# A change to a kernel

A Trainium2 kernel in raw Bass. Each change is traced through the code before it is run; then its result is given, and at the end why.

## The inputs

From the reference program:

~~~python
kernel_name = 'mk_adaln_d1_jaxref_r2_58bae6'
_drawn_inputs = setup_inputs
def setup_inputs(seed: int=0):
    np.random.seed(seed)
    _w = jnp.asarray
    def _L0_attn_setup():
        import jax, jax.numpy as jnp
        import numpy as np
        B, T, D, H = (4, 512, 512, 16)
        key = jax.random.key(seed)
        ks = jax.random.split(key, 7)
        x = jax.random.normal(ks[0], (B, T, D), dtype=jnp.float32)
        scale = 0.02
        Wq = jax.random.normal(ks[1], (D, D), dtype=jnp.float32) * scale
        Wk = jax.random.normal(ks[2], (D, D), dtype=jnp.float32) * scale
        Wv = jax.random.normal(ks[3], (D, D), dtype=jnp.float32) * scale
        bq = jax.random.normal(ks[4], (D,), dtype=jnp.float32) * scale
        bk = jax.random.normal(ks[5], (D,), dtype=jnp.float32) * scale
        bv = jax.random.normal(ks[6], (D,), dtype=jnp.float32) * scale
        temperature = jnp.ones((H, 1, 1), dtype=jnp.float32)
        return {'x': x, 'Wq': Wq, 'bq': bq, 'Wk': Wk, 'bk': bk, 'Wv': Wv, 'bv': bv, 'temperature': temperature}
    _L0_attn_in = _L0_attn_setup()
    def _L0_ffn_setup():
        import jax, jax.numpy as jnp
        import numpy as np
        CAPACITY_FACTOR = 0.5
        key = jax.random.key(seed)
        ks = jax.random.split(key, 5)
        B, S, D, F = (4, 2048, 512, 2048)
        scale_in = 1.0 / np.sqrt(D)
        scale_ff = 1.0 / np.sqrt(F)
        return {'hidden_states': jax.random.normal(ks[0], (B, S, D), dtype=jnp.float32), 'w_router': jax.random.normal(ks[1], (D,), dtype=jnp.float32) * scale_in, 'W1': jax.random.normal(ks[2], (D, F), dtype=jnp.float32) * scale_in, 'b1': jnp.zeros((F,), dtype=jnp.float32), 'W2': jax.random.normal(ks[3], (F, D), dtype=jnp.float32) * scale_ff, 'b2': jnp.zeros((D,), dtype=jnp.float32)}
    _L0_ffn_in = _L0_ffn_setup()
    _L0_c = _w((lambda *s: np.random.randn(*s).astype(np.float32) * 0.05)(8, 512))
    _L0_wmod = _w((lambda *s: np.random.randn(*s).astype(np.float32) * 0.05)(512, 6 * 512) * 512 ** (-0.5))
    _d = {'L0_attn_x': _L0_attn_in['x'], 'L0_attn_Wq': _L0_attn_in['Wq'], 'L0_attn_bq': _L0_attn_in['bq'], 'L0_attn_Wk': _L0_attn_in['Wk'], 'L0_attn_bk': _L0_attn_in['bk'], 'L0_attn_Wv': _L0_attn_in['Wv'], 'L0_attn_bv': _L0_attn_in['bv'], 'L0_attn_temperature': _L0_attn_in['temperature'], 'L0_ffn_w_router': _L0_ffn_in['w_router'], 'L0_ffn_W1': _L0_ffn_in['W1'], 'L0_ffn_b1': _L0_ffn_in['b1'], 'L0_ffn_W2': _L0_ffn_in['W2'], 'L0_ffn_b2': _L0_ffn_in['b2'], 'L0_c': _L0_c, 'L0_wmod': _L0_wmod}
    _x0 = _d['L0_attn_x']
    _d['L0_attn_x'] = jax.random.normal(jax.random.fold_in(jax.random.key(seed), 1), (8, 1024, 512), dtype=_x0.dtype)
    del _x0
    return _d
def setup_inputs(seed=0):
    import zlib
    import numpy as np
    out = dict(_drawn_inputs(seed))
    spreads = {'L0_attn_temperature': (1.0, 0.6), 'L0_ffn_b1': (0.0, 0.8), 'L0_ffn_b2': (0.0, 0.711)}
    factors = {'L0_attn_Wq': 6.634,
     'L0_attn_bq': 8.0,
     'L0_attn_Wk': 7.442,
     'L0_attn_bk': 8.0,
     'L0_attn_Wv': 7.631,
     'L0_attn_bv': 8.0}
    for name, (base, spread) in spreads.items():
        noise = np.random.default_rng([zlib.crc32(name.encode()), seed]).standard_normal(out[name].shape)
        drawn = base * np.exp(spread * noise) if base else spread * noise
        out[name] = jnp.asarray(drawn.astype(out[name].dtype))
    for name, factor in factors.items():
        out[name] = (out[name] * factor).astype(out[name].dtype)
    return out
~~~

## The kernel

This version passes the check below. Parts that the changes do not touch are left out, as marked.

~~~python
from contextlib import ExitStack
import concourse.bass as bass
from concourse import mybir
P = 128
B, T, D = 8, 1024, 512
H = 16
DH = D // H
F = 2048
KEEP = T // 2
CC = D // P
FC = F // P
HG = P // DH
TG = HG * DH * 2
SUBS = 2
PAIRS = SUBS * (T // P)
GB = T // TG
NG = B * GB
NQ = T // P
WS = 64.0
EPS = 1e-5
SLOTS = 3
PROBS = 8
BIG = 1.0e6
GATE_MIN = 0.25
TB = T // P
# ... lines 26 to 28 left out
AX = mybir.AxisListType
F32 = mybir.dt.float32
# ... lines 31 to 43 stand in the diff
        self.tok_i = sb("tok_i", [P, B * TB], I32)
        self.e_neg = sb("e_neg", [P, B * TB])
        self.tokens = sb("tokens", [P, B * TB, 2])
        self.tok8 = sb("tok8", [P, TB, 2])
        self.cmp_out = sb("cmp_out", [P, T], BF16)
        self.tie_out = sb("tie_out", [P, P], BF16)
        self.before = sb("before", [P, TB])
# ... lines 51 to 65 left out
    own = t * P
# ... lines 67 to 71 left out
    own = t * P
# ... lines 73 to 96 left out
def block_phases(nc, x, w_qkv, b_qkv, temperature, w_router, w_ffn, c, w_mod, out, h_rows, mod_rows, sel_rows, score_rows, r):
    scores = r.scores
# ... lines 99 to 103 left out
    x_g = x.rearrange("b (g s h d t) c -> (b g) h t d s c", g=GB, s=SUBS, h=2, t=2)
    out_g = out.rearrange("b (g s h d t) c -> (b g) h t d s c", g=GB, s=SUBS, h=2, t=2)
    h_g = h_rows.rearrange("(n s h d t) c -> n h t d s c", n=NG, s=SUBS, h=2, t=2)
    with ExitStack() as ctx:
        def sb(name, shape, dt):
            return ctx.enter_context(nc.sbuf_tensor(name, shape, dt))
        def pb(name, shape):
            return ctx.enter_context(nc.psum_tensor(name, shape, F32))
        def sem(name):
            return ctx.enter_context(nc.semaphore(name))
        W_LEN, H_LEN, S_LEN, KV_LEN = 2 * CC * D, 2 * CC * 2 * P, 2 * HG * 2 * D, 4 * D
        room1 = sb("room1", [P, 2 * CC * F], F16)
        room2 = sb("room2", [P, 2 * FC * D], F16)
# ... lines 117 to 119 left out
        ident = sb("ident", [P, P], F32)
        bq_col = sb("bq_col", [P, CC], F32)
        k_bias = sb("k_bias", [P, GB, D], F32)
        v_bias = sb("v_bias", [P, D], F32)
        router_row = sb("router_row", [P, D], F32)
        temp_all = sb("temp_all", [P, H], F32)
        temp_col = sb("temp_col", [P, GB], F32)
        tempw_col = sb("tempw_col", [P, GB], F32)
        mod_table = sb("mod_table", [P, B + 1, 2 * CC], F32)
        mod_now = sb("mod_now", [P, 2 * CC], F32)
# ... lines 130 to 132 left out
        xt = [room3[:, (i + 1) // 2, 2 * ((i + 1) % 2):2 * ((i + 1) % 2) + 2, :] for i in range(3)] + [sb("xt3", [P, SUBS, D], F32)]
# ... lines 134 to 140 left out
        k16, v16 = (room2[:, S_LEN + i * KV_LEN:S_LEN + (i + 1) * KV_LEN].rearrange("p (a n) -> p a n", a=2) for i in range(2))
        hT32 = room2[:, S_LEN + 2 * KV_LEN:S_LEN + 3 * KV_LEN].bitcast(F32).rearrange("p (c n) -> p c n", c=CC)
        kv32 = [room2[:, S_LEN + 3 * KV_LEN + i * 2 * D:S_LEN + 3 * KV_LEN + (i + 1) * 2 * D].bitcast(F32) for i in range(2)]
        stacks = [room2[:, 0:S_LEN].rearrange("p (k h n) -> p k h n", k=2, h=HG), sb("stacks1", [P, 2, HG, 2 * D], F16)]
        qT = [sb(f"qT{i}", [P, CC, 2 * P], F32) for i in range(2)]
        qn = sb("qn", [P, 2, 2, 2, DH], F32)
        probs = sb("probs", [P, PROBS, T], F32)
# ... lines 148 to 153 left out
        var2 = sb("var2", [P, SUBS], F32)
        nmean2 = sb("nmean2", [P, SUBS], F32)
        rstd2 = sb("rstd2", [P, SUBS], F32)
        hbuf = sb("hbuf", [P, 2, SUBS, D], F32)
        base = sb("base", [P, 2, SUBS, D], F32)
# ... lines 159 to 169 stand in the diff
        w1_16 = room1[:].rearrange("p (z c n) -> p z c n", z=2, c=CC)
        w2_16 = room2[:].rearrange("p (z f n) -> p z f n", z=2, f=FC)
# ... lines 172 to 198 left out
        s_s8 = sem("s_s8")
# ... lines 200 to 215 left out
        s_out = [sem(f"s_out{i}") for i in range(2)]
        s_c = sem("s_c")
# ... lines 218 to 224 stand in the diff
        s_modst = sem("s_modst")
        s_stk = [[[sem(f"s_stk{k}{i}{s}") for s in range(SUBS)] for i in range(2)] for k in range(2)]
# ... lines 227 to 230 left out
        s_v = sem("s_v")
        s_wsplit = sem("s_wsplit")
        s_ce = sem("s_ce")
# ... lines 234 to 247 stand in the diff
        s_agg1 = sem("s_agg1")
# ... lines 249 to 255 left out
        kv_pe = sem("kv_pe")
        kv_evac = sem("kv_evac")
        kv_bias = sem("kv_bias")
        kv_hi = sem("kv_hi")
        kv_split = sem("kv_split")
# ... lines 261 to 272 left out
        s_dot = sem("s_dot")
        s_var2 = sem("s_var2")
        s_r2 = sem("s_r2")
        s_xh2 = sem("s_xh2")
# ... lines 277 to 288 stand in the diff
        LAG = 4
        def ring_at(p, h2):
            u = 2 * p + h2
# ... lines 292 to 303 left out
        LAST = B - 1
# ... lines 305 to 313 left out
        def n_of(bb, par, per, off):
# ... lines 315 to 355 stand in the diff
                sp.wait_ge(kv_split, split_count)
                for hq in heads:
                    for blk in range(P // DH):
                        sp.dma_start(stacks[m_par][DH * blk:DH * (blk + 1), k, hq, :],
                                     src[DH * hq:DH * (hq + 1), parts[blk], :]).then_inc(s_stk[k][m_par][hq // 2], 16)
            def store_rows(n, par):
                for h2 in range(2):
                    for t in range(2):
                        at = DH * (2 * h2 + t)
# ... lines 365 to 383 stand in the diff
                with nc.allow_non_contiguous_dma(reason="number and weight of 512 tokens"):
                    sp.wait_ge(r.s_sel, n_of(bb, par, 16 * TB, 16 * TB))
# ... lines 386 to 433 left out
            sp.wait_ge(s_sc, 16 * B)
            load_scores(1)
            for j in range(4, 6):
# ... lines 437 to 443 stand in the diff
            sp.wait_ge(s_sc, 16 * (B + 1))
            def ffn(bb, par, first, last, peeled):
                sp.wait_ge(y_done, n_of(bb, par, KT, 0) + 1)
                sp.dma_start(gb_row[:, par], mod_rows[bb * 2 + par, 3].partition_broadcast(P)).then_inc(s_gb[par], 16)
# ... lines 448 to 458 left out
        def _(pe):
# ... lines 460 to 497 left out
            def products(p):
                i = p % NQ
                for h2 in range(2):
                    for half in range(2):
                        at = DH * (2 * h2 + half)
                        mm = nc.tensor.matmul(acc[at:at + DH, :], qn[:, (p // 2) % 2, p % 2, h2, :],
                                              probs[:, (2 * p + h2) % PROBS, half * D:(half + 1) * D],
                                              start=(i == 0), stop=(i == NQ - 1))
                return mm
            pe.wait_ge(s_id, 2)
            pe.wait_ge(s_c, 16)
# ... lines 509 to 554 stand in the diff
                if cc == 0:
                    pe.wait_ge(s_gh[par], bb * (16 * KT) + 16 * KT)
                for kt in range(KT):
                    mm = nc.tensor.transpose(dst[:, kt * P:(kt + 1) * P], hs[par][:, kt, cc * P:(cc + 1) * P], ident[:])
                mm.then_inc(ft_pe, 1)
            def body(b, last):
                for g in range(GB):
                    n4 = b * (GB * 4) + 4 * (g + 1)
                    n2 = b * (GB * 2) + 2 * (g + 1)
                    nxt = (g + 1) % 2
# ... lines 565 to 635 left out
            def ffn(bb, par, first, last, peeled):
# ... lines 637 to 639 left out
                for f in range(FC):
# ... lines 641 to 643 left out
                    if not last and f >= FC - CC:
                        cc, nb, npar = f - (FC - CC), bb + (par == 1), 1 - par
                        if first and cc == 1:
                            pe.wait_ge(acc_free, 2 * NG + 1)
                        if cc >= 2:
                            pe.wait_ge(ft_lo, n_of(nb, npar, CC, cc - 1))
                        transpose_kept(nb, npar, cc, aux[cc % 2])
                ff2_of(bb, par, FC - 1)
# ... lines 652 to 661 stand in the diff
                    act.wait_ge(kv_split, free)
                nc.scalar.activation(kv32[kk % 2][:], src, ACT.Identity,
                                     scale=tempw_col[:, g:g + 1] if kk < 2 else 1.0 / WS).then_inc(kv_evac, 1)
# ... lines 665 to 671 left out
            def evac_q(par, s, count, src=pj[:]):
                act.wait_ge(q_pe, count)
                for ci in range(2):
                    cc = 2 * s + ci
                    a = nc.scalar.activation(qT[par][:, cc, :], src[:, ci * 2 * P:(ci + 1) * 2 * P], ACT.Identity,
                                             bias=bq_col[:, cc:cc + 1], scale=1.0 / WS)
                a.then_inc(q_evac, 1)
            def exp_unit(b, g, p, h2, entries=1):
                u = 2 * p + h2
                act.wait_ge(max_done, unit_no(b, g, u))
                if h2 == 0:
                    act.wait_ge(pv_done, pair_no(b, g, p))
                nc.scalar.activation(probs[:, u % PROBS, :], slot(g, ring_at(p, h2)), ACT.Exp,
                                     bias=nmax[:, u % PROBS:u % PROBS + 1],
                                     accum_out=rsum[:, (u // 4) % 2, u % 4:u % 4 + 1]).then_inc(slot_free, entries)
# ... lines 687 to 696 stand in the diff
            def high_part(j):
                k = j // 2
                act.wait_ge(s_stage[j], 16)
                if j % 2 == 0:
                    dst = w1_16[:, 0, :, k * D:(k + 1) * D]
                else:
                    dst = w2_16[:, 0, 4 * k:4 * (k + 1), :]
                nc.scalar.activation(dst, stage[:, j % 2], ACT.Identity, scale=WS).then_inc(w_hi, 1)
# ... lines 705 to 707 left out
            def body(b, last):
                for g in range(GB):
                    n4 = b * (GB * 4) + 4 * (g + 1)
                    n2 = b * (GB * 2) + 2 * (g + 1)
                    end = last and g == GB - 1
                    for p in range(PAIRS):
                        exp_unit(b, g, p, 0)
                        if p < 12 and p % 3 == 2 and not end:
# ... lines 716 to 724 stand in the diff
                                    act.wait_ge(s_stk[k][1][s], stk_count(LAST, GB - 1))
# ... lines 726 to 744 left out
            def ffn(bb, par, first, last, peeled):
                for f in range(FC):
                    act.wait_ge(g_split, n_of(bb, par, FC, f + 1))
                    act.wait_ge(ff1_pe, n_of(bb, par, FC, f + 1))
                    nc.scalar.activation(g32[:, f % 2, :], ff[f % 2], ACT.Gelu_apprx_tanh, bias=b1_col[:, f:f + 1],
                                         scale=1.0 / WS).then_inc(gelu_done, 1)
# ... lines 751 to 753 left out
                        high_part(4)
# ... lines 755 to 762 stand in the diff
                        high_part(7)
# ... lines 764 to 771 left out
        def _(dve):
# ... lines 773 to 776 left out
            nc.vector.memset(r.first[:], 0.0)
# ... lines 778 to 783 stand in the diff
            nc.vector.memset(acc[:], 0.0).then_inc(acc_free, 1)
            dve.wait_ge(s_ce, 1)
            nc.vector.tensor_scalar(c_exp[:], c_exp[:], 1.0, None, ALU.add).then_inc(s_v, 1)
# ... lines 787 to 793 stand in the diff
            def stats_of_x(buf, s, loads):
                dve.wait_ge(s_x[buf], loads)
                nc.vector.bn_stats(stats1[:, s, :], xt[buf][:, s, :]).then_inc(s_bn1, 1)
            def aggregate(count):
                wait_alone(s_bn1, count * 2)
                for s in range(SUBS):
                    st = nc.vector.bn_aggr(mv1[:, s, :], stats1[:, s, :])
                st.then_inc(s_agg1, 1)
# ... lines 802 to 815 stand in the diff
                nc.vector.tensor_scalar(w16[:, 0], w_stage[k], WS, None, ALU.mult).then_inc(s_wsplit, 1)
                dve.wait_ge(s_wsplit, 2 * k + 1)
# ... lines 818 to 867 stand in the diff
                    dve.wait_ge(s_ga, b * 16 + 16)
                nc.vector.tensor_tensor(x2[g % 2][:, s, :], acc[:], rows[:, 0, :], ALU.mult).then_inc(acc_free, 1)
            def stats_of_x2(b, g, s):
                dve.wait_ge(x2_done, b * GB + g + 1)
                nc.vector.bn_stats(stats2[:, s, :], x2[(g + 1) % 2][:, s, :]).then_inc(s_bn2, 1)
# ... lines 873 to 877 left out
            def q_over_sums(b, g, quad):
# ... lines 879 to 885 left out
                at = (i // CC) * P + s * 2 * DH
                nc.vector.tensor_tensor(
                    qn[:, par], qT[g % 2][:, i % CC:i % CC + 2, at:at + 2 * DH].rearrange("p c (h j) -> p c h j", j=DH),
                    rinv[:, par, :].rearrange("p (c h) -> p c h", c=2).unsqueeze(3).broadcast_to([P, 2, 2, DH]),
                    ALU.mult).then_inc(qn_done, 1)
            dve.wait_ge(s_xhat, 2)
# ... lines 892 to 898 stand in the diff
                dve.wait_ge(s_exps, count)
                nc.vector.tensor_scalar(r.e_neg[:, part], r.e_neg[:, part], 1.0, None, ALU.add).then_inc(s_tok, 1)
                dve.wait_ge(s_tok, 2 * count)
                nc.vector.reciprocal(r.tokens[:, part, 1], r.e_neg[:, part]).then_inc(s_tok, 1)
            def low_part(j):
# ... lines 904 to 909 left out
                nc.vector.scalar_tensor_tensor(out=lo, in0=stage[:, j % 2], scalar=WS, in1=hi, op0=ALU.mult,
                                               op1=ALU.subtract).then_inc(w_lo, 1)
# ... lines 912 to 914 left out
            def kept_low(bb, par, cc, src):
# ... lines 916 to 923 stand in the diff
                if g == 0 and p in (8, 12):
                    count_before(nc, dve, r, 1 + (p - 8) // 4, only)
                if g == 0 and p in (10, 14):
# ... lines 927 to 935 stand in the diff
                if g == 2 and p == 2:
# ... lines 937 to 940 left out
            def body(b, last):
                for g in range(GB):
                    load = not (last and g >= GB - 3)
                    end = last and g == GB - 1
                    for p in range(PAIRS):
# ... lines 946 to 953 left out
                            gated(b, g, 0)
# ... lines 955 to 973 stand in the diff
                            low_part(0)
# ... lines 975 to 978 left out
            body(LAST, True)
# ... lines 980 to 992 stand in the diff
                    count_above(nc, dve, r, t, count)
                def slots_of_next():
                    find_slots(nc, dve, r, r.tokens[:, bass.ds(nb * (2 * TB) + npar * TB, TB), :], count)
                for f in range(FC):
# ... lines 997 to 999 left out
                    nc.vector.tensor_tensor(g16[:, f % 2, 1, :], g32[:, f % 2, :], g16[:, f % 2, 0, :], ALU.subtract).then_inc(g_split, 1)
# ... lines 1001 to 1068 left out
        def _(pool):
# ... lines 1070 to 1089 left out
            def wait_alone(s, count):
                pool.wait_ge(s, count)
                pool.sem_inc(s_idle, 1)
            def normed(dst, src, mv, var, nmean, rstd, s_agg, s_var, s_r, s_out, count):
# ... lines 1094 to 1099 left out
                for s in range(SUBS):
                    last = nc.gpsimd.tensor_scalar(dst[:, s, :], src[:, s, :], nmean[:, s:s + 1], rstd[:, s:s + 1], ALU.add, ALU.mult)
                last.then_inc(s_out, 1)
            def split_hT(par, count, evacuated):
                wait_alone(*evacuated)
# ... lines 1105 to 1118 stand in the diff
            normed_x(0, 1)
            split_hT(0, 1, (t_evac, 1))
# ... lines 1121 to 1130 stand in the diff
                pool.wait_ge(acc_free, b * (GB * SUBS) + g * SUBS + 2)
                nc.gpsimd.tensor_tensor(x2_b[:], x2_b[:], xt[(g + 3) % 4][:], ALU.add).then_inc(x2_done, 1)
# ... lines 1133 to 1148 left out
            def base_times(b, g):
                par = (g + 1) % 2
                times_row(base[:, par], hbuf[:, par], 3, ALU.mult, b * (3 * GB) + 3 * g + 3)
            def base_plus(b, g):
                par = (g + 1) % 2
# ... lines 1154 to 1160 stand in the diff
                    nc.gpsimd.indirect_dma_start(hs[par][:, kt, :], None, src,
                                                 bass.IndirectOffsetOnAxis(kept_i[:, par, kt:kt + 1], 0)).then_inc(s_gh[par], 16)
            def gather_base(par, src):
                for kt in range(KT):
                    nc.gpsimd.indirect_dma_start(bs[par][:, kt, :], None, src,
                                                 bass.IndirectOffsetOnAxis(kept_i[:, par, kt:kt + 1], 0)).then_inc(s_gbs[par], 16)
            def body(b, last):
                for g in range(GB):
                    n4 = b * (GB * 4) + 4 * (g + 1)
                    n3 = b * GB + g + 3
                    nxt = (g + 1) % GB
# ... lines 1172 to 1176 left out
                        normed_x((g + 2) % 4, n3)
                    behind_qn(b, g, 1)
# ... lines 1179 to 1202 stand in the diff
                    base_times(b, g)
                    if last and g == GB - 2:
                        store_kept(nc, r, sel_rows, range(TB // 4, TB // 2))
                    behind_qn(b, g, 7)
# ... lines 1207 to 1251 left out
    mod_rows = nc.dram_tensor("mod_rows", (B, 4, D), F32, kind="Internal").ap()
    sel_rows = nc.dram_tensor("sel_rows", (B * KEEP, 2), F32, kind="Internal").ap()
    score_rows = nc.dram_tensor("score_rows", (B, T), F32, kind="Internal").ap()
# ... lines 1255 to 1275 left out
~~~

## The check

Each version is built for the chip and then run in the instruction-level simulator with its race detector on. The run must end, and the outputs must be finite and agree with the reference within bounds. A version can fail by a data race, a semaphore race, a deadlock, NaN or inf, wrong values, a read of memory that it has not written, or a refusal by the build. The simulator fills memory that was never written with NaN and refuses most reads of bytes that still belong to an earlier tile. The race detector takes semaphore waits and drains, with what follows from them, as order. Queue order serves between TensorE's matmuls and transposes, except in the row-tile case below; on another engine it does not order a compute instruction's write after an earlier compute instruction's read, whatever the distance. It also counts as data races, when nothing orders them, two engines on one PSUM bank and 32-partition quadrant, reads included; two matmuls from different row tiles of one tiling mode into one bank and quadrant; and two Pool instructions in which different Q7 cores both read or both write the same 16 partitions, the cores being counted from each operand's start partition. A wait on an engine's compute instruction covers its earlier compute instructions. Most reads of SBUF or PSUM bytes last written under another tensor's name are refused, padding included.

## Change 1, to the kernel above

~~~diff
--- before.py
+++ after.py
@@ -31,13 +31,14 @@
 F16 = mybir.dt.float16
 BF16 = mybir.dt.bfloat16
 I32 = mybir.dt.int32
+AHEAD = 2 * SUBS
 class Ranks:
     def __init__(self, nc, ctx):
         def sb(name, shape, dt=F32):
             return ctx.enter_context(nc.sbuf_tensor(name, shape, dt))
         def sem(name):
             return ctx.enter_context(nc.semaphore(name))
-        self.scores = sb("scores", [P, 2 * NG + 2])
+        self.scores = sb("scores", [P, AHEAD + 2 * NG])
         self.srow = sb("srow", [P, T])
         self.s8 = sb("s8", [P, TB])
         self.earlier = sb("earlier", [P, P], BF16)
@@ -159,11 +160,11 @@
         dot_out = sb("dot_out", [P, 2, D], BF16)
         c_sb = x2[0][0:B, 0]
         c_exp = sb("c_exp", [P, CC, B], F32)
-        cT = sb("cT", [P, CC, B], F32)
-        mod_c = sb("mod_c", [P, CC, B, 4], F32)
-        sign = sb("sign", [P, CC, B], F32)
-        size = sb("size", [P, CC, B], F32)
-        mod_b = base[0:4 * B, 0, 0]
+        cT = sb("cT", [P, CC, DH], F32)
+        first_sb = sb("first_sb", [P, D // 2], F32)
+        one_row = sb("one_row", [P, 1], F32)
+        mod_b = base[:, 0, 0]
+        sign, size = hbuf[0:2 * DH, 0, 0], hbuf[0:2 * DH, 0, 1]
         acc = pb("acc", [P, D])
         sc = pb("sc", [P, SLOTS, 2 * D])
         pj = pb("pj", [P, D])
@@ -218,7 +219,8 @@
         s_bk = sem("s_bk")
         s_in = sem("s_in")
         s_w = [sem(f"s_w{i}") for i in range(3)]
-        s_wm = [sem(f"s_wm{i}") for i in range(6)]
+        s_wa = [sem(f"s_wa{i}") for i in range(CC)]
+        s_wb = [sem(f"s_wb{i}") for i in range(CC)]
         s_x = [sem(f"s_x{i}") for i in range(4)]
         s_ga = sem("s_ga")
         s_rows = sem("s_rows")
@@ -234,14 +236,17 @@
         s_ct = sem("s_ct")
         s_ctc = sem("s_ctc")
         s_mod = sem("s_mod")
-        s_modg = sem("s_modg")
+        s_modc = sem("s_modc")
         s_modv = sem("s_modv")
+        s_first = sem("s_first")
         s_zero = sem("s_zero")
         s_sc = sem("s_sc")
         s_exps = sem("s_exps")
         s_tok = sem("s_tok")
         s_temp = sem("s_temp")
         s_bias = sem("s_bias")
+        v_hi = sem("v_hi")
+        s_one = sem("s_one")
         s_table = sem("s_table")
         s_now = sem("s_now")
         s_bn1 = sem("s_bn1")
@@ -277,12 +282,12 @@
         s_hm = sem("s_hm")
         post_done = sem("post_done")
         block = ctx.enter_context(nc.Block())
-        wm_stage = [probs[:, 2 * j:2 * j + 2, :].rearrange("p a (b n) -> p (a b) n", n=D) for j in range(4)]
-        wm_stage += [stacks[1][:, j].bitcast(F32).rearrange("p a n -> p (a n)").rearrange("p (c n) -> p c n", c=CC) for j in range(2)]
+        wa_stage = stacks[1][:].rearrange("p k h n -> p (k h n)").bitcast(F32).rearrange("p (c n) -> p c n", c=CC)
+        wb_stage = [probs[:, 2 * cc:2 * cc + 2, :].rearrange("p a n -> p (a n)") for cc in range(CC)]
         w_stage = [stacks[0][:, j].bitcast(F32).rearrange("p a n -> p (a n)").rearrange("p (c n) -> p c n", c=CC) for j in range(2)]
         w_stage += [hbuf[:].rearrange("p a b n -> p (a b) n")]
         bk_stage = kv32[1]
-        MOD_ORDER = (1, 0, 2, 3, 4, 5)
+        LATE_MODS = ((2, 0), (5, 3), (4, 1), (3, 2))
         UNITS = 2 * PAIRS
         RING = UNITS + 1
         T_AT = 20
@@ -315,41 +320,36 @@
             return bb * (2 * per) + (per * par + off)
         def only(per, off):
             return off
-        mod_cols = sc[:, 0, 0:6 * CC * B].rearrange("p (j c b) -> p j c b", j=6, c=CC)
-        mod_rows_ps = sc[0:4 * B, 1, 0:D]
-        kv_first = [pj[:], sc[:, 1, 0:D], sc[:, 1, D:2 * D], acc[:]]
-        q_first = [pj[:], acc[:]]
+        first_ps = sc[:, 0, 0:D // 2]
+        first_t = sc[:, 0, D:D + 2 * P]
+        late_ps = sc[:, 1, 0:D]
+        kv_first = [pj[:], sc[:, 1, D:2 * D], sc[:, 0, 0:D], acc[:]]
+        q_first = [pj[:], sc[:, 1, D:2 * D]]
         @block.sync
         def _(sp):
             for i in range(2):
                 sp.sem_inc(s_st[i], 16)
-            sp.dma_start(c_sb[:], c).then_inc(s_c, 16)
             def load_x(i, n):
                 for h2 in range(2):
                     for t in range(2):
                         at = DH * (2 * h2 + t)
                         sp.dma_start(xt[i][at:at + DH], x_g[n, h2, t]).then_inc(s_x[i], 16)
-            def stage_mod(j):
-                m = MOD_ORDER[j]
-                sp.dma_start(wm_stage[j], w_mod[:, m * D:(m + 1) * D].rearrange("(c p) n -> p c n", p=P)).then_inc(s_wm[j], 16)
             def stage_w(k, w):
                 sp.dma_start(w_stage[k], w.rearrange("(c p) n -> p c n", p=P)).then_inc(s_w[k], 16)
-            load_x(0, 0)
-            stage_mod(0)
-            stage_mod(1)
+            for cc in range(CC):
+                sp.dma_start(wa_stage[:, cc], w_mod[cc * P:(cc + 1) * P, 0:2 * D]).then_inc(s_wa[cc], 16)
             sp.dma_start(bk_stage, bk.partition_broadcast(P)).then_inc(s_bk, 16)
             sp.dma_start(temp_all[:], temperature.rearrange("h a b -> (h a b)").partition_broadcast(P)).then_inc(s_bk, 16)
             stage_w(0, Wk)
             load_x(1, 1)
-            stage_mod(2)
             stage_w(1, Wv)
             sp.dma_start(v_bias[:], bv.partition_broadcast(P)).then_inc(s_in, 16)
             with nc.allow_non_contiguous_dma(reason="512 biases, once"):
                 sp.dma_start(bq_col[:], bq.rearrange("(c p) -> p c", p=P)).then_inc(s_in, 16)
             stage_w(2, Wq)
+            for cc in range(CC):
+                sp.dma_start(wb_stage[cc], w_mod[cc * P:(cc + 1) * P, 2 * D:6 * D]).then_inc(s_wb[cc], 16)
             load_x(2, 2)
-            for j in range(3, 6):
-                stage_mod(j)
             sp.dma_start(router_row[:], w_router.partition_broadcast(P)).then_inc(s_in, 16)
             def replicate(m_par, k, split_count, heads=range(HG)):
                 src, parts = ((k16, (0, 0, 1, 1)), (v16, (0, 1, 0, 1)))[k]
@@ -365,19 +365,19 @@
                         sp.dma_start(h_g[n, h2, t], hbuf[at:at + DH, par]).then_inc(s_st[par], 16)
                         sp.dma_start(out_g[n, h2, t], base[at:at + DH, par]).then_inc(s_st[par], 16)
             sp.wait_ge(s_wsplit, 4)
-            for heads in (range(0, HG // 2), range(HG // 2, HG)):
-                replicate(0, 0, 2, heads)
-                replicate(0, 1, 4, heads)
+            replicate(0, 0, 2)
+            replicate(0, 1, 4, range(HG // 2, HG))
             sp.wait_ge(s_modv, 1)
-            sp.dma_start(mod_rows.rearrange("b r n -> (b r) n"), mod_b).then_inc(s_modst, 16)
+            for i, (_, row) in enumerate(LATE_MODS):
+                sp.dma_start(mod_rows[:, row], mod_b[DH * i:DH * i + B]).then_inc(s_modst, 16)
             with nc.allow_non_contiguous_dma(reason="2048 biases, once"):
                 sp.dma_start(b1_col[:], b1.rearrange("(f p) -> p f", p=P)).then_inc(s_b, 16)
-            sp.wait_ge(s_modst, 16)
+            sp.wait_ge(s_modst, 4 * 16)
             def number(e):
                 return e if isinstance(e, int) else sp.snap(e)
             def store_scores(k):
                 with nc.allow_non_contiguous_dma(reason="4 byte scores, a few thousand in all"):
-                    sp.dma_start(score_rows[k].rearrange("(t p) -> p t", p=P), scores[:, bass.ds(k * TB + 2, TB)]).then_inc(s_sc, 16)
+                    sp.dma_start(score_rows[k].rearrange("(t p) -> p t", p=P), scores[:, bass.ds(k * TB + AHEAD, TB)]).then_inc(s_sc, 16)
             def load_scores(bat):
                 sp.dma_start(r.srow[:], score_rows[bat].partition_broadcast(P)).then_inc(r.s_srow, 16)
             def load_kept(bb, par):
@@ -437,7 +437,7 @@
                 load_weights(j)
             sp.wait_ge(post_done, NG + 1)
             store_rows(NG - 1, (NG - 1) % 2)
-            sp.wait_ge(s_dot, 2 * NG + 2)
+            sp.wait_ge(s_dot, 2 * NG + 3)
             store_scores(B - 1)
             for j in range(6, 8):
                 load_weights(j)
@@ -509,46 +509,52 @@
             for cc in range(CC):
                 mm = nc.tensor.transpose(pj[:, cc * B:(cc + 1) * B], c_sb[:, cc * P:(cc + 1) * P], ident[0:B, 0:B])
             mm.then_inc(s_ct, 1)
-            def modulate(j):
-                pe.wait_ge(s_wm[j], 16)
-                for cc in range(CC):
-                    for ci in range(CC):
-                        mm = nc.tensor.matmul(mod_cols[:, j, cc], wm_stage[j][:, ci, cc * P:(cc + 1) * P], cT[:, ci, :],
-                                              start=(ci == 0), stop=(ci == CC - 1))
+            def first_modulation(cc):
+                pe.wait_ge(s_wa[cc], 16)
+                for i in range(4):
+                    mm = nc.tensor.matmul(first_ps[DH * i:DH * (i + 1), :], cT[:, cc, :], wa_stage[:, cc, i * (D // 2):(i + 1) * (D // 2)],
+                                          start=(cc == 0), stop=(cc == CC - 1))
+                mm.then_inc(s_mod, 1)
+            def late_modulation(cc):
+                pe.wait_ge(s_wb[cc], 16)
+                for i, (j, _) in enumerate(LATE_MODS):
+                    mm = nc.tensor.matmul(late_ps[DH * i:DH * (i + 1), :], cT[:, cc, :], wb_stage[cc][:, (j - 2) * D:(j - 1) * D],
+                                          start=(cc == 0), stop=(cc == CC - 1))
                 mm.then_inc(s_mod, 1)
             def keys_or_values(kk):
                 if kk % 2 == 0:
                     pe.wait_ge(s_wsplit, 2 + kk)
                 whole(kv_slice(0, kk, kv_first[kk]))
             pe.wait_ge(s_ctc, 1)
-            modulate(0)
-            modulate(1)
+            for cc in range(CC):
+                first_modulation(cc)
+            pe.wait_ge(s_first, 1)
+            for k in range(2):
+                mm = nc.tensor.transpose(first_t[:, k * P:(k + 1) * P], first_sb[:, k * P:(k + 1) * P], ident[:])
+            mm.then_inc(s_ct, 1)
             pe.wait_ge(s_xhat, 1)
             transposes(sc[:, 2, :])
             pe.wait_ge(s_ht, 1)
             keys_or_values(0)
             keys_or_values(1)
-            pe.wait_ge(s_table, 1)
-            modulate(2)
+            late_modulation(0)
             keys_or_values(2)
+            late_modulation(1)
             pe.wait_ge(acc_free, 1)
             keys_or_values(3)
+            late_modulation(2)
             pe.wait_ge(t_evac, 1)
             pe.wait_ge(s_xhat, 2)
             transposes(sc[:, 2, :])
-            for j in range(3, 6):
-                modulate(j)
+            late_modulation(3)
             pe.wait_ge(kv_evac, 4)
             pe.wait_ge(s_wsplit, 6)
             whole(q_slice(0, 0, q_first[0]))
-            pe.wait_ge(s_v, 10)
-            for cc in range(CC):
-                mm = nc.tensor.transpose(mod_rows_ps[:, cc * P:(cc + 1) * P], mod_c[:, cc].rearrange("p b r -> p (b r)"), ident[:])
-            mm.then_inc(s_ct, 1)
             whole(q_slice(0, 1, q_first[1]))
+            pe.wait_ge(s_table, 1)
+            pe.wait_ge(s_modc, 1)
             pe.wait_ge(q_evac, 2)
             pe.wait_ge(t_evac, 2)
-            pe.wait_ge(s_modv, 1)
             pe.wait_ge(qn_done, 1)
             products(NQ)
             def transpose_kept(bb, par, cc, dst):
@@ -652,10 +658,22 @@
             batches(pe, ffn)
         @block.scalar
         def _(act):
+            act.dma_start(c_sb, c).then_inc(s_c, 16)
+            for h2 in range(2):
+                for t in range(2):
+                    at = DH * (2 * h2 + t)
+                    act.dma_start(xt[0][at:at + DH], x_g[0, h2, t]).then_inc(s_x[0], 16)
             act.wait_ge(s_const, 1)
             nc.scalar.activation(warm[:], warm[:], ACT.Exp).then_inc(slot_free, SLOTS)
             act.wait_ge(s_ct, 1)
             nc.scalar.activation(c_exp[:], pj[:, 0:CC * B].rearrange("p (c b) -> p c b", c=CC), ACT.Exp, scale=-1.0).then_inc(s_ce, 1)
+            act.wait_ge(s_bk, 2 * 16)
+            for hq in range(HG):
+                part = slice(DH * hq, DH * (hq + 1))
+                a = nc.scalar.activation(temp_col[part], temp_all[part].rearrange("p (g q) -> p q g", q=HG)[:, hq], ACT.Identity)
+            a.then_inc(s_temp, 1)
+            act.wait_ge(s_mod, CC)
+            nc.scalar.activation(first_sb[:], first_ps, ACT.Identity).then_inc(s_first, 1)
             def evac_kv(g, kk, count, free, src=pj[:]):
                 act.wait_ge(kv_pe, count)
                 if free is not None:
@@ -687,10 +705,18 @@
             act.wait_ge(s_now, 1)
             evac_t(sc[:, 2, :], 1).then_inc(t_evac, 1)
             act.wait_ge(s_bias, 2)
-            for kk in range(4):
-                evac_kv(0, kk, kk + 1, kk - 1 if kk >= 2 else None, kv_first[kk])
+            for kk in range(2):
+                evac_kv(0, kk, kk + 1, None, kv_first[kk])
             act.wait_ge(s_ht, 1)
             evac_t(sc[:, 2, :], 2).then_inc(t_evac, 1)
+            act.wait_ge(s_mod, 2 * CC)
+            act.wait_ge(s_one, 2)
+            nc.scalar.activation(mod_b, late_ps, ACT.Identity, bias=one_row[:, 0:1]).then_inc(s_modc, 1)
+            act.wait_ge(kv_split, 4)
+            for hq in range(HG // 2):
+                for blk in range(P // DH):
+                    act.dma_start(stacks[0][DH * blk:DH * (blk + 1), 1, hq, :],
+                                  v16[DH * hq:DH * (hq + 1), blk % 2, :]).then_inc(s_stk[1][0][hq // 2], 16)
             act.wait_ge(s_in, 3 * 16)
             for i in range(2):
                 evac_q(0, i, i + 1, q_first[i])
@@ -716,9 +742,9 @@
                             evac_kv((g + 1) % GB, p // 3, n4 + p // 3 + 1, n4 + p // 3 - 1)
                         if (p == 13 or p == 15) and not end:
                             evac_q((g + 1) % 2, (p - 13) // 2, n2 + (p - 13) // 2 + 1)
-                        if last and g == 1 and p == 0:
-                            act.wait_ge(s_dot, 2 * (NG - 3))
-                            nc.scalar.activation(r.e_neg[:, 0:LAST * TB], scores[:, 2:2 + LAST * TB], ACT.Exp, scale=-1.0).then_inc(s_exps, 1)
+                        if last and g == 1 and p == 2:
+                            act.wait_ge(s_dot, 2 * (NG - 3) + 1)
+                            nc.scalar.activation(r.e_neg[:, 0:LAST * TB], scores[:, AHEAD:AHEAD + LAST * TB], ACT.Exp, scale=-1.0).then_inc(s_exps, 1)
                         if end and p == 3:
                             for k in range(2):
                                 for s in range(SUBS):
@@ -755,8 +781,8 @@
                     if first and f == 5:
                         high_part(5)
                     if first and f == 6:
-                        act.wait_ge(s_dot, 2 * NG + 2)
-                        nc.scalar.activation(r.e_neg[:, LAST * TB:], scores[:, 2 + LAST * TB:], ACT.Exp, scale=-1.0).then_inc(s_exps, 1)
+                        act.wait_ge(s_dot, 2 * NG + 3)
+                        nc.scalar.activation(r.e_neg[:, LAST * TB:], scores[:, AHEAD + LAST * TB:], ACT.Exp, scale=-1.0).then_inc(s_exps, 1)
                     if first and f == 7:
                         high_part(6)
                     if first and f == 9:
@@ -778,6 +804,10 @@
             dve.sem_inc(acc_out, 1)
             dve.sem_inc(y_done, 1)
             dve.sem_inc(g_split, 2)
+            nc.vector.memset(cT[:], 0.0)
+            nc.vector.memset(one_row[:], 0.0).then_inc(s_one, 1)
+            dve.wait_ge(s_one, 1)
+            nc.vector.memset(one_row[2 * DH:3 * DH], 1.0).then_inc(s_one, 1)
             nc.vector.memset(rsum[:], 1.0)
             nc.vector.memset(qT[1][:], 0.0)
             nc.vector.memset(qn[:], 0.0).then_inc(qn_done, 1)
@@ -787,7 +817,7 @@
             dve.wait_ge(s_v, 1)
             nc.vector.reciprocal(c_exp[:], c_exp[:]).then_inc(s_v, 1)
             dve.wait_ge(s_v, 2)
-            nc.vector.tensor_tensor(cT[:], pj[:, 0:CC * B].rearrange("p (c b) -> p c b", c=CC), c_exp[:], ALU.mult).then_inc(s_ctc, 1)
+            nc.vector.tensor_tensor(cT[:, :, 0:B], pj[:, 0:CC * B].rearrange("p (c b) -> p c b", c=CC), c_exp[:], ALU.mult).then_inc(s_ctc, 1)
             def wait_alone(s, count):
                 dve.wait_ge(s, count)
                 dve.sem_inc(s_idle, 1)
@@ -802,14 +832,24 @@
             for s in range(SUBS):
                 stats_of_x(0, s, 64)
             aggregate(1)
-            dve.wait_ge(s_mod, 2)
-            for j, add in ((0, 1.0), (1, 0.0)):
-                last = nc.vector.tensor_scalar(mod_now[:, j * CC:(j + 1) * CC], mod_cols[:, j, :, 0], add, None, ALU.add)
+            dve.wait_ge(s_temp, 1)
+            nc.vector.tensor_scalar(tempw_col[:], temp_col[:], 1.0 / WS, None, ALU.mult).then_inc(s_bias, 1)
+            for g in range(GB):
+                last = nc.vector.tensor_scalar(k_bias[:, g, :], bk_stage, temp_col[:, g:g + 1], None, ALU.mult)
+            last.then_inc(s_bias, 1)
+            dve.wait_ge(s_ct, 2)
+            cols = first_t.rearrange("p (k m h r) -> p m h k r", k=2, m=2, h=2)
+            for m, add in ((1, 1.0), (0, 0.0)):
+                now = mod_now[:, (1 - m) * CC:(2 - m) * CC].rearrange("p (h k) -> p h k", h=2)
+                last = nc.vector.tensor_scalar(now, cols[:, m, :, :, 0], add, None, ALU.add)
             last.then_inc(s_now, 1)
-            for j, add in ((0, 1.0), (1, 0.0)):
-                part = slice(j * CC, (j + 1) * CC)
-                nc.vector.tensor_scalar(mod_table[:, B, part], mod_cols[:, j, :, B - 1], add, None, ALU.add)
-                last = nc.vector.tensor_scalar(mod_table[:, 0:B, part].rearrange("p b c -> p c b"), mod_cols[:, j], add, None, ALU.add)
+            for m, add in ((1, 1.0), (0, 0.0)):
+                part = slice((1 - m) * CC, (2 - m) * CC)
+                after = mod_table[:, B, part].rearrange("p (h k) -> p h k", h=2)
+                nc.vector.tensor_scalar(after, cols[:, m, :, :, B - 1], add, None, ALU.add)
+                for h in range(2):
+                    table = mod_table[:, 0:B, (1 - m) * CC + 2 * h:(1 - m) * CC + 2 * h + 2].rearrange("p b k -> p k b")
+                    last = nc.vector.tensor_scalar(table, cols[:, m, h, :, 0:B], add, None, ALU.add)
             last.then_inc(s_table, 1)
             def split_w(k, w16):
                 dve.wait_ge(s_w[k], 16)
@@ -818,50 +858,43 @@
                 nc.vector.scalar_tensor_tensor(out=w16[:, 1], in0=w_stage[k], scalar=WS, in1=w16[:, 0],
                                                op0=ALU.mult, op1=ALU.subtract).then_inc(s_wsplit, 1)
             split_w(0, wk16)
-            dve.wait_ge(s_bk, 2 * 16)
-            for hq in range(HG):
-                part = slice(DH * hq, DH * (hq + 1))
-                last = nc.vector.tensor_copy(temp_col[part], temp_all[part].rearrange("p (g q) -> p q g", q=HG)[:, hq])
-            last.then_inc(s_temp, 1)
-            dve.wait_ge(s_temp, 1)
-            nc.vector.tensor_scalar(tempw_col[:], temp_col[:], 1.0 / WS, None, ALU.mult).then_inc(s_bias, 1)
-            for g in range(GB):
-                last = nc.vector.tensor_scalar(k_bias[:, g, :], bk_stage, temp_col[:, g:g + 1], None, ALU.mult)
-            last.then_inc(s_bias, 1)
             dve.wait_ge(s_xhat, 1)
             for s in range(SUBS):
                 stats_of_x(1, s, 64)
             aggregate(2)
             split_w(1, wv16)
             split_w(2, wq16)
+            dve.wait_ge(s_in, 3 * 16)
+            for kk in (2, 3):
+                dve.wait_ge(kv_split, kk - 1)
+                dve.wait_ge(kv_pe, kk + 1)
+                dve.wait_ge(kv_evac, kk)
+                nc.vector.scalar_tensor_tensor(out=kv32[kk % 2], in0=kv_first[kk], scalar=1.0 / WS, in1=v_bias[:],
+                                               op0=ALU.mult, op1=ALU.add).then_inc(kv_evac, 1)
+                dve.wait_ge(kv_evac, kk + 1)
+                part = v16[:, :, (kk - 2) * D:(kk - 1) * D]
+                nc.vector.tensor_copy(part[:, 0], kv32[kk % 2]).then_inc(v_hi, 1)
+                dve.wait_ge(v_hi, kk - 1)
+                dve.wait_ge(kv_split, kk)
+                nc.vector.tensor_tensor(part[:, 1], kv32[kk % 2], part[:, 0], ALU.subtract).then_inc(kv_split, 1)
             def row_max(b, g, p, h2):
                 u = 2 * p + h2
                 dve.wait_ge(score_pe, unit_no(b, g, u))
                 nc.vector.tensor_reduce(nmax[:, u % PROBS:u % PROBS + 1], slot(g, ring_at(p, h2)), AX.X, ALU.max,
                                         negate=True).then_inc(max_done, 1)
-            dve.wait_ge(s_mod, 6)
-            for j, row, add in ((2, 0, 0.0), (3, 2, 0.0), (4, 1, 1.0), (5, 3, 0.0)):
-                last = nc.vector.tensor_scalar(mod_c[:, :, :, row], mod_cols[:, j], add, None, ALU.add)
-            last.then_inc(s_modg, 1)
-            dve.wait_ge(s_modg, 1)
-            v = 2
-            for row in (0, 3):
-                gate = mod_c[:, :, :, row]
-                nc.vector.tensor_scalar(sign[:], gate, 0.0, 2.0, ALU.is_ge, ALU.mult).then_inc(s_v, 1)
-                nc.vector.scalar_tensor_tensor(out=size[:], in0=gate, scalar=-1.0, in1=gate, op0=ALU.mult, op1=ALU.max).then_inc(s_v, 1)
-                dve.wait_ge(s_v, v + 2)
-                nc.vector.tensor_scalar(sign[:], sign[:], -1.0, None, ALU.add).then_inc(s_v, 1)
-                dve.wait_ge(s_v, v + 3)
-                nc.vector.scalar_tensor_tensor(out=gate, in0=size[:], scalar=GATE_MIN, in1=sign[:],
-                                               op0=ALU.max, op1=ALU.mult).then_inc(s_v, 1)
-                dve.wait_ge(s_v, v + 4)
-                v += 4
-            dve.wait_ge(s_ct, 2)
-            nc.vector.tensor_copy(mod_b, mod_rows_ps).then_inc(s_modv, 1)
+            dve.wait_ge(s_modc, 1)
+            gates = mod_b[0:2 * DH]
+            nc.vector.tensor_scalar(sign, gates, 0.0, 2.0, ALU.is_ge, ALU.mult).then_inc(s_v, 1)
+            nc.vector.scalar_tensor_tensor(out=size, in0=gates, scalar=-1.0, in1=gates, op0=ALU.mult, op1=ALU.max).then_inc(s_v, 1)
+            dve.wait_ge(s_v, 4)
+            nc.vector.tensor_scalar(sign, sign, -1.0, None, ALU.add).then_inc(s_v, 1)
+            dve.wait_ge(s_v, 5)
+            nc.vector.scalar_tensor_tensor(out=gates, in0=size, scalar=GATE_MIN, in1=sign,
+                                           op0=ALU.max, op1=ALU.mult).then_inc(s_modv, 1)
             def dot_router(s, b, g):
                 nc.vector.scalar_tensor_tensor(out=dot_out[:, s], in0=hbuf[:, (g + 1) % 2, s, :], scalar=1.0, in1=router_row[:],
                                                op0=ALU.mult, op1=ALU.mult,
-                                               accum_out=scores[:, bass.ds(b * (2 * GB) + 2 * g + s, 1)]).then_inc(s_dot, 1)
+                                               accum_out=scores[:, bass.ds(b * (2 * GB) + 2 * g + s + SUBS, 1)]).then_inc(s_dot, 1)
             def gated(b, g, s):
                 dve.wait_ge(pv_done, pair_no(b, g, s * NQ + NQ - 1) + LAG)
                 if g == 0 and s == 0:
@@ -892,7 +925,6 @@
             for s in range(SUBS):
                 stats_of_x(2, s, 64)
             aggregate(3)
-            dve.wait_ge(s_in, 3 * 16)
             dve.wait_ge(r.s_const, 2)
             nc.vector.tensor_copy(r.tokens[:, :, 0], r.tok_i[:]).then_inc(s_tok, 1)
             def weights(part, count):
@@ -916,8 +948,8 @@
                 dve.wait_ge(ft_hi, n_of(bb, par, CC, cc + 1))
                 nc.vector.tensor_tensor(fT16[par][1][:, cc, :], src, fT16[par][0][:, cc, :], ALU.subtract).then_inc(ft_lo, 1)
             def rank_first(g, p):
-                if g == 0 and p == 7:
-                    nc.vector.tensor_copy(r.s8[:], scores[:, 2:2 + TB]).then_inc(s_s8, 1)
+                if g == 0 and p == 6:
+                    nc.vector.tensor_copy(r.s8[:], scores[:, AHEAD:AHEAD + TB]).then_inc(s_s8, 1)
                     dve.wait_ge(s_s8, 1)
                     dve.wait_ge(r.s_srow, 16)
                     count_above(nc, dve, r, 0, only)
@@ -927,9 +959,9 @@
                     count_above(nc, dve, r, 1 + (p - 10) // 4, only)
                 if g == 1 and p in (0, 4, 8, 12):
                     count_before(nc, dve, r, 3 + p // 4, only)
-                if g == 1 and p in (2, 7, 10, 14):
+                if g == 1 and p in (2, 6, 10, 14):
                     count_above(nc, dve, r, 3 + p // 4, only)
-                if g == 1 and p == 1:
+                if g == 1 and p == 5:
                     weights(slice(0, LAST * TB), 1)
                 if g == 2 and p == 0:
                     count_before(nc, dve, r, 7, only)
@@ -955,19 +987,21 @@
                         row_max(b, g, p, 1)
                         if p % 2 == 0:
                             q_over_sums(b, g - (p == 0), (p // 2 - 1) % (PAIRS // 2))
-                        if p == 5 or p == 6:
-                            stats_of_x2(b, g, p - 5)
-                        if p == 6:
+                        if p == 1:
+                            dot_router(1, b, g - 1)
+                        if p == 5 or p == 7:
+                            stats_of_x2(b, g, (p - 5) // 2)
+                        if p == 7:
                             aggregate2(b, g)
-                        if (p == 9 or p == 11) and load:
+                        if (p == 9 or p == 13) and load:
                             if p == 9:
                                 dve.wait_ge(s_xhat, b * GB + g + 3)
-                            stats_of_x((g + 3) % 4, (p - 9) // 2, b * 64 + 64 * ((g + 3) // 4 + 1))
-                        if p == 11 and load:
+                            stats_of_x((g + 3) % 4, (p - 9) // 4, b * 64 + 64 * ((g + 3) // 4 + 1))
+                        if p == 14 and load:
                             aggregate(b * GB + g + 4)
-                        if p == 13 or p == 15:
+                        if p == 15:
                             dve.wait_ge(s_hm, b * (3 * GB) + 3 * g + 2)
-                            dot_router((p - 13) // 2, b, g)
+                            dot_router(0, b, g)
                         if last:
                             rank_first(g, p)
                         if end and p == 7:
@@ -980,13 +1014,14 @@
             q_over_sums(B, -1, PAIRS // 2 - 1)
             low_part(1)
             gated(B, -1, 1)
+            dot_router(1, B, -1)
             def ffn(bb, par, first, last, peeled):
                 nb, npar = bb + (par == 1), 1 - par
                 def count(per, off):
                     return n_of(nb, npar, per, off)
                 def count_tile(t):
                     if t == 0:
-                        nc.vector.tensor_copy(r.s8[:], scores[:, bass.ds(nb * (2 * TB) + npar * TB + 2, TB)]).then_inc(s_s8, 1)
+                        nc.vector.tensor_copy(r.s8[:], scores[:, bass.ds(nb * (2 * TB) + npar * TB + AHEAD, TB)]).then_inc(s_s8, 1)
                         dve.wait_ge(s_s8, count(1, 1))
                         dve.wait_ge(r.s_srow, count(16, 16))
                     count_before(nc, dve, r, t, count)
@@ -1105,14 +1140,14 @@
                 nc.gpsimd.tensor_scalar(hT16[par][:, 0], hT32[:], 1.0, 1.0, ALU.mult, ALU.mult).then_inc(s_hi, 1)
                 pool.wait_ge(s_hi, count)
                 nc.gpsimd.tensor_tensor(hT16[par][:, 1], hT32[:], hT16[par][:, 0], ALU.subtract).then_inc(s_ht, 1)
-            def split_kv(g, kk, count):
+            def split_kv(g, kk, count, own):
                 dst = (k16, v16)[kk // 2][:, :, (kk % 2) * D:(kk % 2 + 1) * D]
                 row = k_bias[:, g, :] if kk < 2 else v_bias[:]
                 pool.wait_ge(kv_evac, count)
                 nc.gpsimd.tensor_tensor(kv32[kk % 2][:], kv32[kk % 2][:], row, ALU.add).then_inc(kv_bias, 1)
-                wait_alone(kv_bias, count)
+                wait_alone(kv_bias, own)
                 nc.gpsimd.tensor_scalar(dst[:, 0], kv32[kk % 2][:], 1.0, 1.0, ALU.mult, ALU.mult).then_inc(kv_hi, 1)
-                pool.wait_ge(kv_hi, count)
+                pool.wait_ge(kv_hi, own)
                 nc.gpsimd.tensor_tensor(dst[:, 1], kv32[kk % 2][:], dst[:, 0], ALU.subtract).then_inc(kv_split, 1)
             def normed_x(i, count):
                 normed(xhat, xt[i], mv1, var1, nmean1, rstd1, s_agg1, s_var1, s_r1, s_xhat, count)
@@ -1121,10 +1156,8 @@
             pool.wait_ge(t_pe, 1)
             normed_x(1, 2)
             pool.wait_ge(s_bias, 2)
-            for kk in range(4):
-                if kk == 2:
-                    pool.wait_ge(s_in, 3 * 16)
-                split_kv(0, kk, kk + 1)
+            for kk in range(2):
+                split_kv(0, kk, kk + 1, kk + 1)
             split_hT(1, 2, (t_evac, 2))
             def residual(b, g):
                 x2_b = x2[(g + 1) % 2]
@@ -1154,7 +1187,7 @@
                 nc.gpsimd.tensor_tensor(base[:, par], base[:, par], x2[par][:], ALU.add).then_inc(post_done, 1)
             def behind_qn(b, g, j):
                 wait_alone(qn_done, b * (GB * PAIRS // 2) + g * (PAIRS // 2) + j + 2)
-            pool.wait_ge(s_modst, 16)
+            pool.wait_ge(s_modst, 4 * 16)
             def gather_h(bb, par, src):
                 wait_alone(s_ids, n_of(bb, par, 1, 1))
                 for kt in range(KT):
@@ -1179,24 +1212,24 @@
                     if end:
                         gather_h(0, 0, h_rows[0:T])
                     else:
-                        split_kv(nxt, 0, n4 + 1)
+                        split_kv(nxt, 0, n4 + 1, n4 + -1)
                     behind_qn(b, g, 2)
                     residual(b, g)
+                    behind_qn(b, g, 3)
                     if not end:
-                        split_kv(nxt, 1, n4 + 2)
-                    behind_qn(b, g, 3)
+                        split_kv(nxt, 1, n4 + 2, n4 + 0)
                     normed_before(b, g)
                     if last and g == GB - 2:
                         wait_alone(r.s_slot, 1)
                         store_kept(nc, r, sel_rows, range(0, TB // 4))
                     behind_qn(b, g, 4)
                     if not end:
-                        split_kv(nxt, 2, n4 + 3)
+                        split_kv(nxt, 2, n4 + 3, n4 + 1)
                     h_times(b, g)
                     behind_qn(b, g, 5)
                     h_plus(b, g)
                     if not end:
-                        split_kv(nxt, 3, n4 + 4)
+                        split_kv(nxt, 3, n4 + 4, n4 + 2)
                     behind_qn(b, g, 6)
                     if prep:
                         split_hT(g % 2, n3, (slot_free, freed(b, g, T_AT) + SLOTS))
~~~

### Trace

Constants: HG=4, TG=256, GB=4, NG=32, NQ=8, PAIRS=16, CC=4.

1. The hunks, in order.
 - `scores` widens from 66 to 68 columns; AHEAD=4.
 - `cT` becomes [P,4,32]; `first_sb` and `one_row` are new; `mod_b` is `base[:,0,0]`; `sign`/`size` lie in `hbuf`.
 - s_wm, s_modg become s_wa, s_wb, s_modc, s_first, v_hi, s_one.
 - `wa_stage` fills stacks[1], `wb_stage` fills probs.
 - PSUM: `first_ps` sc0 first bank, `first_t` sc0 second, `late_ps` sc1 first; `kv_first`, `q_first` move.
 - SP: new weight loads, half of the V replication leaves, four `mod_rows` stores; s_dot target 67.
 - PE: modulation in two parts.
 - ACT: c and first x loads, temperature columns, two modulation evacuations, half of the V replication.
 - DVE: V evacuation and split, gates on rows, dots moved to p=15 and the next p=1, other moves.
 - Pool: `split_kv` takes a separate own count.

2. Modulation layout. `first_ps[32i:32i+32]` holds c times w_mod columns 256i..256i+255. After transpose k, column 128k+32i+r on partition p is modulation column 256i+128k+p of batch r. With i=2m+h, the pattern `(k m h r)` with r=32 is right, and chunk = 2h+k matches `(h k)` in mod_now. m=1 gets 1.0 and goes to columns 0..3, as MOD_ORDER (1,0,...) placed it. The table slice starting at 2h with k in 0,1 agrees.

3. Late rows. LATE_MODS puts modulations 2, 5, 4, 3 on partitions 0, 32, 64, 96. `one_row[64:96]` is 1.0, so modulation 4 gets the +1 as before. Rows 0, 3, 1, 2 match the old table. The gates are rows 0 and 3, so `mod_b[0:64]` is exactly the gates. Each store takes 8 rows, 4*16 in all, and both waiters use 64.

4. Accumulation. Do four interleaved groups in one bank clear each other? Each output is one 32-partition quadrant, and the Trainium skill's PSUM page makes the `first_mm` zero region bank × quadrants written. Groups in different quadrants are independent, and the contraction uses all 128 rows, so there is no second row tile. `late_ps` groups stay open across `keys_or_values`, which write pj, sc1 second, sc0 first and acc: other banks.

5. PSUM reuse.
 - sc0 first: ACT reads it before s_first; PE waits `s_first` 1 before writing kk=2.
 - sc0 second: DVE reads `cols` up to s_table; PE waits `s_table` before the scores.
 - pj: `s_ctc` covers DVE and, through s_ce, ACT. 
 - q_first: pj and sc1 second follow `kv_evac` 4. 
 - sc1 first: PE waits `s_modc` 1 before the body. 
 - acc: kk=3 waits acc_free 1, and `products(NQ)` follows kv_evac 4.

6. kv counts. kv_evac goes 1, 2 by ACT; DVE waits `kv_evac` kk=2 before adding 3, then waits 3 before 4. kv_split goes 1, 2 by Pool; DVE waits `kv_split` kk before adding 3 and 4. No other order can meet these waits. Overwriting kv32[0] at kk=2 waits kv_split 1, kv32[1] waits 2: Pool has finished each. ACT's next writing of kv32[0] waits n4-1=3, DVE's kk=2. Pool's own counts: 1, 2 at the start, then n4-1=3, 4, 5, 6 at g=0, matching kv_bias and kv_hi.

7. Removed waits. Pool no longer waits s_in before reading v_bias in the body. It waits kv_evac n4+3 there, incremented by ACT behind `act.wait_ge(s_in, 3 * 16)`, which closes it. DVE's s_bk wait went to ACT; DVE waits s_temp, which follows it, and reads `bk_stage` before ACT writes kv32[1] (s_bias 2).

8. hbuf as scratch. Could `sign` overwrite Wq while `split_w(2)` still reads it? Queue order is no answer on DVE. The V loop, however, waits `kv_evac` 3, raised by a later DVE instruction; that covers the split. Inside the gate chain s_v 4 and 5 cover the RAW and WAR pairs. cT's partial write follows the s_one wait that covers its memset.

9. The first early dot. At b=0, g=0, p=1 `dot_router(1, 0, -1)` reads `hbuf[:,0,1]`: Wq from the load and `size`, both written under hbuf, both waited for, finite. It writes column 1, below AHEAD.

10. Score indices. Group 0 is dotted at g=1: s=0 column 4, s=1 from p=1 of g=2, column 5. `dot_router(1,B,-1)` writes 65, group 30. Totals are 32+32+1+2=67 if two final dots stay in the left-out part, as the old 66=64+2 implies; the last columns are 66 and 67 of 68. ACT's 2*(NG-3)+1=59 is reached at body 29, p=1, before ACT's use at p=2; DVE's weights at p=5 follow.

11. hbuf overwrite after the later dot. Body g dots `hbuf[g%2]` at p=1; Pool rewrites that half in body g+1, and even Pool's wait for qn in body g passes p=6 of DVE. The s=0 dot at p=15 waits the same s_hm. Closed.

12. The loop's `store_scores` on SP is not printed. A batch's final dot now comes one count later (8k+11 rather than 8k+10), so a hidden exact wait would be one short. The target lines are left out; no finding.

13. Moved statistics. (p-5)//2 gives 0, 1 at 5, 7; (p-9)//4 gives 0, 1 at 9, 13; aggregates at 7 and 14. Pool's normed_x in the next body takes the count from p=14. stats_of_x2 at p=5 needs the residual, which needs nothing of DVE later than qn at p=4. No cycle.

14. ACT DMAs into stacks[0] follow kv_split 4, a DVE instruction after the Wk and Wv splits. Heads 0, 1 use s_stk[1][0][0] with 8 transfers, SP's 2, 3 use [1]. Block `blk % 2` equals parts (0,1,0,1).

15. Startup cycle? PE first part needs s_ctc and s_wa; ACT needs s_mod 4; DVE s_now needs s_temp and s_ct 2; PE's kk=0 needs Pool's s_ht, from ACT's t_evac 1. kk=2, 3 need splits and s_wb, kk=3 also acc_free 1. ACT's second t_evac needs s_xhat 2, from DVE's aggregate(2), which precedes the V loop. The chain ends.

16. Sizes: stacks[1] is 8192 fp16 = 4096 fp32 = 4×1024; wb is 4×2048 = all of probs. SBUF grows under 1 KiB; the total cannot be formed. DVE takes one PSUM input each time.

17. Nothing printed fails. The riskiest new access is the `sign` write over Wq in hbuf, closed by `dve.wait_ge(kv_evac, kk + 1)`. What remains is a possible unseen s_dot waiter on SP, and with it a data race. The forecast is a pass.

Verdict before the run: it passes the check (chance of passing: 73 in 100).

### Result

The version failed with a data race.

~~~text
RaceCondition: Single-core race (core 0)
WRITE(room2) without proper synchronization with prior op READ(room2) that updates s_stk001 to 32, but this WRITE only waited on s_stk001 >= 0. The prior op is SDMA packets on HWDGE queue of SP (qSPDynamicHW) engines 0,1,2,3,4,5,6,7,8,9,10,11,12,13,14,15 (#33 on engine 0).
Prior Instruction I-89 :  SP DMACopy out=[dt.float16@room2_set+526336:[[16384, 32], [1, 1024]]] in=[dt.float16@room2_set+1056768:[[16384, 32], [1, 1024]]] queue=qSPDynamicHW mode=Copy oob_is_err=True cce_op=AluOpType.bypass single_packet=False ant_dge_precooked=False  update:S[s_stk001]+=16
Current Instruction I-10932 :  PL TensorScalarPtr out=[dt.float16@room2_set+8192:[[16384, 128], [1, 512]]] in=[dt.float32@room2_set+7168:[[8192, 128], [1, 512]], 1, 1] op0=AluOpType.mult reverse0=False op1=AluOpType.mult reverse1=False apply_transpose=False is_tensor_scalar_addr=False is_scalar_tensor_tensor=False is_tensor_tensor_scan=False negate_second_output=False  update:S[kv_hi]++1
~~~

## Trying a fix

Pool's `kv_hi` instruction writes columns 8192 to 8703 of room2, the first half of `k16[:, 0]`, in the first body. The SP copy behind `s_stk001` (K, stack 0, heads 2 and 3) still reads it on engines 0 to 15; likely PE waits for those heads only at the later pairs. Before the change, one 32-row store from `mod_b` ran behind all replication. It spread over 16 engines, and a later packet's write in a ring follows earlier reads, so `s_modst` 16 covered them. The change's `mod_b[DH * i:DH * i + B]` stores have 8 rows: they use 8 engines each, always the lowest, leaving 8 to 15 uncovered. Pool must wait for the reads themselves. V rows shared the lost cover, and half moved to ACT's ring, so all four semaphores are taken, each 8 copies or 128.

~~~diff
--- before.py
+++ after.py
@@ -1189,4 +1189,7 @@
                 wait_alone(qn_done, b * (GB * PAIRS // 2) + g * (PAIRS // 2) + j + 2)
             pool.wait_ge(s_modst, 4 * 16)
+            for k in range(2):
+                for s in range(SUBS):
+                    pool.wait_ge(s_stk[k][0][s], (HG // SUBS) * (P // DH) * 16)
             def gather_h(bb, par, src):
                 wait_alone(s_ids, n_of(bb, par, 1, 1))
~~~

All first replications now finish before Pool enters its body and rewrites `k16` or `v16`. They depend only on splits that precede that point, so no cycle appears. Each semaphore receives exactly 128 first; the next increments come for a later group that reuses stack 0, after PE has waited for the same 128, so the waits should not race. No space is added. The remaining risk is a hidden second fault, above all a wait on `s_dot` that SP's left-out lines may hold. Chance of passing: 74 in 100.

The patched version passed the check.

The run confirms that the four added waits end the race; the patched version was not run on a chip. They cure it, since Pool now waits for the copies that read `k16` and `v16`. The need for those on heads 0 and 1, and on V, is not proven. Pool can no longer enter its first body before the first replication has ended. The first replications do not depend only on splits, as the try wrote: ACT's V copies also stand behind `act.wait_ge(s_mod, 2 * CC)` and `act.wait_ge(s_one, 2)` in ACT's queue. Neither waits for Pool's body, so there is still no cycle. What PE waits for was a guess at left-out lines.

## Why change 1 failed

The Trainium skill's DMA page decides this: an HWDGE copy's completion increment says something only of the engines that the copy uses, and the sequencer posts the rest at once, without waiting for data. What protected these lines before was `pool.wait_ge(s_modst, 16)` on a store that reached every engine of the replicas. On a chip the overwrite is equally unordered, so wrong K rows are possible (not run).

The trace in hindsight. Step 3 made a true statement but stopped short: "Each store takes 8 rows, 4*16 in all, and both waiters use 64." It checked the arithmetic of the count and took `s_modst` to mean only that `mod_rows` had landed. It never asked what else `pool.wait_ge(s_modst, 16)` had been ordering, though `replicate`, the stores and Pool's `split_kv` are all printed.

Step 14 checked the V writes into `stacks[0]`, but no replica DMA's read of `k16` or `v16` against Pool's next writes. Step 6 treated `kv32` reuse and the Pool counts, again without the `k16` readers.

Step 17's "Nothing printed fails" is false, since the fault lies in the printed SP and Pool lines, and it named the wrong risk. The possible `s_dot` waiter of step 12 is not in the message, and the patched version, which leaves SP's lines unchanged, passed.

To carry over. When a DMA whose semaphore is waited on is reshaped, recompute its engine count from the slowest dimension that is not 1, on both sides, and list the earlier DMAs of that queue whose reads the wait had covered. Check the readers of each replication source against its next writer.
